# A change to a kernel

A Trainium2 kernel in Tile for eight cores. Each change is traced through the code before it is run; then its result is given, and at the end why.

## The inputs

From the reference program:

~~~python
kernel_name = 'mk_decoder_preln_d1_seqx_r4_195fe3'
~~~

The reference program's inputs, by name, type and shape, before any split over the cores:

~~~text
x: bfloat16 [16, 128, 1024]
ctx_4096: bfloat16 [16, 128, 1024]
L0_attn_Wq: bfloat16 [1024, 1024]
L0_attn_Wk: bfloat16 [1024, 256]
L0_attn_Wv: bfloat16 [1024, 256]
L0_attn_Wo: bfloat16 [1024, 1024]
L0_ffn_W_res: bfloat16 [16, 1024]
L0_ffn_W_pre: bfloat16 [4, 1024]
L0_ffn_W_post: bfloat16 [4, 1024]
L0_ffn_H_res_base: bfloat16 [4, 4]
L0_ffn_H_pre_base: bfloat16 [4]
L0_ffn_H_post_base: bfloat16 [4]
L0_ffn_gate: bfloat16 [1]
L0_ffn_W_branch: bfloat16 [256, 256]
~~~

## The kernel

This version passes the check below.

~~~python
import numpy as np
import ml_dtypes
from concourse import mybir
from concourse import replica_groups as rg
F32 = mybir.dt.float32
BF = mybir.dt.bfloat16
ALU = mybir.AluOpType
AF = mybir.ActivationFunctionType
X = mybir.AxisListType.X
NEG = -1.0e9
ATT = ((11500, 16000), (20500, 25000))
CTX = (8000, 18000)
CORES = [list(range(8))]
def input_shard_spec():
    s = (("core_a", "core_b", "hbm"), None, None)
    return {"x": s, "ctx_4096": s}
def _consts():
    n = 128
    t = np.arange(n)
    I = np.eye(n)
    def fwd(freqs, even):
        m = np.zeros((n, n))
        ang = 2 * np.pi * np.outer(t, freqs) / n
        m[:, :64] = np.cos(ang)
        m[:, 64:] = -np.sin(ang)
        if even:
            m[:, 64] = (-1.0) ** t
        return m
    fe = np.arange(64)
    fo = np.arange(64) + 0.5
    Fe, Fo = fwd(fe, True), fwd(fo, False)
    def inv(freqs, even, conj_first, scale):
        g1 = np.zeros((n, n))
        g2 = np.zeros((n, n))
        ang = 2 * np.pi * np.outer(freqs, t) / n
        c, s = np.cos(ang) * 2 / n, np.sin(ang) * 2 / n
        g1[:64], g1[64:] = c, c
        sgn = 1.0 if conj_first else -1.0
        g2[:64], g2[64:] = sgn * s, -sgn * s
        if even:
            g1[0] = 1.0 / n
            g1[64] = (-1.0) ** t / n
            g2[0] = 0
            g2[64] = 0
        return g1 * scale, g2 * scale
    G1, G2 = inv(fe, True, True, 1.0)
    Ge1, Ge2 = inv(fe, True, False, 0.5)
    Go1, Go2 = inv(fo, False, False, 0.5)
    D = I.copy()
    D[127, :] -= 1.0
    sel = np.zeros((n, n))
    sel[127, :] = 1.0
    R = np.zeros((n, n))
    for b in range(4):
        for d in range(16):
            R[b * 32 + d + 16, b * 32 + d] = -1.0
            R[b * 32 + d, b * 32 + d + 16] = 1.0
    invf = 1.0 / (500000.0 ** (np.arange(0, 32, 2) / 32.0))
    ang = np.outer(np.tile(invf, 8), t)
    cos, sin = np.cos(ang), np.sin(ang)
    mN = np.where(t[None, :] > t[:, None], NEG, 0.0)
    first = dict(ident=I, R=R, cos=cos, sin=sin)
    second = dict(mN=mN, DFe=D @ Fe, DFo=D @ Fo, Fe=Fe, Fo=Fo, G1=G1, G2=G2, Ge1=Ge1, Ge2=Ge2, Go1=Go1, Go2=Go2, sel=sel)
    return first, second
def kernel(tc, ins, outs):
    nc = tc.nc
    V, S, T, G = nc.vector, nc.scalar, nc.tensor, nc.gpsimd
    out = outs[0]
    first, second = _consts()
    pools = []
    def bfarr(d):
        return np.concatenate([d[k] for k in d], axis=1).astype(ml_dtypes.bfloat16)
    import contextlib
    with contextlib.ExitStack() as es:
        cp = es.enter_context(tc.sbuf_pool(name="cp", bufs=1))
        wk = es.enter_context(tc.sbuf_pool(name="wk", bufs=2))
        w8 = es.enter_context(tc.sbuf_pool(name="w8", bufs=8))
        w4 = es.enter_context(tc.sbuf_pool(name="w4", bufs=4))
        big = es.enter_context(tc.sbuf_pool(name="big", bufs=1))
        wqp = es.enter_context(tc.sbuf_pool(name="wqp", bufs=4))
        psB = es.enter_context(tc.psum_pool(name="psB", bufs=7))
        psX = es.enter_context(tc.psum_pool(name="psX", bufs=1))
        def pb(dt=F32):
            w = 512 if dt == F32 else 1024
            return psB.tile([128, w], dt, name="pb")
        def mm(o, l, r, start, stop, **kw):
            T.matmul(o, l, r, start=start, stop=stop, skip_group_check=True, **kw)
        S.preload_act_table_set("natural_log_exp_and_others")
        eps = cp.tile([128, 2], F32, name="eps")
        V.memset(eps[:, 0:1], 1e-5)
        V.memset(eps[:, 1:2], 1.1920929e-07)
        wz = cp.tile([128, 512], BF, name="wz")
        V.memset(wz[:], 1.0)
        x = cp.tile([128, 2, 1024], BF, name="x")
        for b in range(2):
            nc.sync.dma_start(x[:, b], ins["x"][b])
        cst1 = cp.tile([128, 128 * len(first)], BF, name="cst1")
        c1 = nc.inline_tensor(bfarr(first), name="cst_first")
        G.dma_start(cst1[:], c1[:, :])
        cst2 = cp.tile([128, 128 * len(second)], BF, name="cst2")
        c2 = nc.inline_tensor(bfarr(second), name="cst_second")
        C = {}
        for i, k in enumerate(first):
            C[k] = cst1[:, i * 128 : (i + 1) * 128]
        for i, k in enumerate(second):
            C[k] = cst2[:, i * 128 : (i + 1) * 128]
        ident = C["ident"]
        wkk = cp.tile([128, 8, 256], BF, name="wkk")
        nc.sync.dma_start(wkk[:], ins["L0_attn_Wk"][:, :].rearrange("(a p) n -> p a n", p=128))
        wv = cp.tile([128, 8, 256], BF, name="wv")
        nc.sync.dma_start(wv[:], ins["L0_attn_Wv"][:, :].rearrange("(a p) n -> p a n", p=128))
        wqv = ins["L0_attn_Wq"][:, :].rearrange("(a p) n -> p a n", p=128)
        wqs = []
        for a in range(4):
            wq = wqp.tile([128, 2, 1024], BF, name="wq")
            nc.sync.dma_start(wq[:], wqv[:, 2 * a : 2 * a + 2])
            wqs.append(wq)
        nc.sync.dma_start(cst2[:], c2[:, :])
        ctx = cp.tile([128, 2, 1024], BF, name="ctx")
        for b in range(2):
            nc.sync.dma_start(ctx[:, b], ins["ctx_4096"][b])
        wo = big.tile([128, 8, 1024], BF, name="wo", offset=0)
        wov = ins["L0_attn_Wo"][:, :].rearrange("(a p) n -> p a n", p=128)
        for a in range(2):
            nc.sync.dma_start(wo[:, 4 * a : 4 * a + 4], wov[:, 4 * a : 4 * a + 4])
        wb = cp.tile([128, 2, 256], BF, name="wb")
        nc.sync.dma_start(wb[:], ins["L0_ffn_W_branch"][:, :].rearrange("(a p) n -> p a n", p=128))
        wc = cp.tile([24, 1024], BF, name="wc")
        nc.sync.dma_start(wc[0:16], ins["L0_ffn_W_res"][:, :])
        nc.sync.dma_start(wc[16:20], ins["L0_ffn_W_pre"][:, :])
        nc.sync.dma_start(wc[20:24], ins["L0_ffn_W_post"][:, :])
        base = cp.tile([128, 25], BF, name="base")
        nc.sync.dma_start(base[:, 0:16], ins["L0_ffn_H_res_base"][:, :].flatten().partition_broadcast(128))
        nc.sync.dma_start(base[:, 16:20], ins["L0_ffn_H_pre_base"][:].partition_broadcast(128))
        nc.sync.dma_start(base[:, 20:24], ins["L0_ffn_H_post_base"][:].partition_broadcast(128))
        nc.sync.dma_start(base[:, 24:25], ins["L0_ffn_gate"][:].partition_broadcast(128))
        wq2 = big.tile([128, 8, 2, 4, 128], BF, name="wq2", offset=16384)
        vO = cp.tile([128, 2, 8, 40], BF, name="vO")
        G.memset(vO[:], 1.0)
        warm = pb()
        for _ in range(12):
            mm(warm[:], wz[:, 0:128], wz[:], True, True)
        def ln_stats(src, tag):
            st = wk.tile([128, 2, 6], F32, name="st")
            for h in range(2):
                V.bn_stats(st[:, h], src[:, 512 * h : 512 * h + 512])
            return ln_fin(st, tag)
        def ln_fin(st, tag):
            mv = wk.tile([128, 2], F32, name="mv")
            V.bn_aggr(mv[:], st[:])
            lv = wk.tile([128, 1], F32, name="lv")
            S.activation(lv[:], mv[:, 1:2], AF.Ln, bias=eps[:, 0:1])
            rs = wk.tile([128, 1], F32, name="rs" + tag)
            S.activation(rs[:], lv[:], AF.Exp, scale=-0.5)
            nmr = wk.tile([128, 1], F32, name="nmr" + tag)
            V.scalar_tensor_tensor(nmr[:], mv[:, 0:1], -1.0, rs[:], ALU.mult, ALU.mult)
            return mv, rs, nmr
        xT = cp.tile([128, 8, 2, 128], BF, name="xT")
        for b in range(2):
            mv, rs, nmr = ln_stats(x[:, b], "1")
            xh = wk.tile([128, 1024], BF, name="xh", tag="xh")
            V.tensor_scalar(xh[:], x[:, b], rs[:], nmr[:], ALU.mult, ALU.add)
            pt = pb(BF)
            for k in range(8):
                T.transpose(pt[:, 128 * k : 128 * k + 128], xh[:, 128 * k : 128 * k + 128], ident)
            (S.copy if b == 0 else V.tensor_copy)(xT[:, :, b], pt[:].rearrange("p (k t) -> p k t", k=8))
        for a in range(4):
            for i in range(2):
                for h in range(2):
                    V.tensor_copy(wq2[:, 2 * a + i, h].rearrange("p j (r d) -> p j r d", r=4), wqs[a][:, i, 512 * h : 512 * h + 512].rearrange("p (r j d) -> p j r d", r=4, j=4))
        cosb = C["cos"].unsqueeze(1).to_broadcast([128, 4, 128])
        sinb = C["sin"].unsqueeze(1).to_broadcast([128, 4, 128])
        qT = cp.tile([128, 8, 256], BF, name="qT")
        kT = cp.tile([128, 2, 256], BF, name="kT")
        def rope(pq, dst):
            qr = w4.tile([128, 512], BF, name="qr", tag="tq")
            S.copy(qr[:], pq[:])
            yield 700
            q3 = qr[:].rearrange("p (m t) -> p m t", t=128)
            qc = w4.tile([128, 512], BF, name="qc", tag="ta")
            qs = w4.tile([128, 512], BF, name="qs", tag="tb")
            V.tensor_tensor(qc[:].rearrange("p (m t) -> p m t", t=128), q3, cosb, op=ALU.mult)
            V.tensor_tensor(qs[:].rearrange("p (m t) -> p m t", t=128), q3, sinb, op=ALU.mult)
            yield 900
            pr = pb()
            mm(pr[:], ident, qc[:], True, False)
            mm(pr[:], C["R"], qs[:], False, True)
            yield 650
            S.copy(dst, pr[:].rearrange("p (m t) -> p m t", m=2))
        def t_k():
            pk = pb()
            for hf in range(2):
                for a in range(8):
                    mm(pk[:, 256 * hf : 256 * hf + 256], wkk[:, a, 128 * hf : 128 * hf + 128], xT[:, a].rearrange("p b t -> p (b t)"), a == 0, a == 7)
            yield 2300
            yield from rope(pk, kT[:])
        def t_q(m2):
            pq = pb()
            for mi in range(2):
                m = 2 * m2 + mi
                for a in range(8):
                    mm(pq[:, 256 * mi : 256 * mi + 256], wq2[:, a, m // 4, m % 4], xT[:, a].rearrange("p b t -> p (b t)"), a == 0, a == 7)
            yield 2300
            yield from rope(pq, qT[:, 2 * m2 : 2 * m2 + 2])
        def t_v():
            for b in range(2):
                pv = pb()
                for a in range(8):
                    mm(pv[:, 0:256], xT[:, a, b], wv[:, a], a == 0, a == 7)
                yield 1200
                S.copy(vO[:, b, :, 0:32], pv[:, 0:256].rearrange("p (g d) -> p g d", g=8))
        wcT = cp.tile([128, 8, 24], BF, name="wcT")
        g1 = cp.tile([128, 4], F32, name="g1")
        gi = cp.tile([128, 16], F32, name="gi")
        omg = cp.tile([128, 1], F32, name="omg")
        def t_wc():
            pw = pb(BF)
            for k in range(8):
                T.transpose(pw[:, 24 * k : 24 * k + 24], wc[0:24, 128 * k : 128 * k + 128], ident[0:24, 0:24])
            V.tensor_copy(wcT[:], pw[:, 0:192].rearrange("p (k n) -> p k n", k=8))
            V.tensor_scalar(g1[:, 0:1], base[:, 24:25], -80.0, None, ALU.max)
            S.activation(g1[:, 1:2], g1[:, 0:1], AF.Exp, scale=-1.0)
            V.tensor_scalar(g1[:, 2:3], g1[:, 1:2], 1.0, None, ALU.add)
            V.reciprocal(g1[:, 3:4], g1[:, 2:3])
            G.memset(gi[:], 0.0)
            V.tensor_scalar(omg[:], g1[:, 3:4], -1.0, 1.0, ALU.mult, ALU.add)
            for i in range(4):
                V.tensor_copy(gi[:, 5 * i : 5 * i + 1], omg[:])
            yield 500
        SC = 1.0 / np.sqrt(32.0)
        x1s, Hs = {}, {}
        mN = C["mN"].unsqueeze(1).to_broadcast([128, 4, 128])
        cxT = {b: wk.tile([128, 8, 128], BF, name="ctxT") for b in range(2)}
        def t_att(b, hf):
            bs = slice(128 * b, 128 * b + 128)
            ctxT = cxT[b]
            cx = w4.tile([128, 512], BF, name="cx", tag="tc")
            negm = w4.tile([128, 4, 4], BF, name="negm")
            pn = [pb() for r in range(4)]
            for r in range(4):
                mm(pn[r][:].rearrange("p (j k) -> p j k", j=4), ident, mN, True, False)
            for j in range(4):
                for r in range(4):
                    rs = slice(32 * r, 32 * r + 32)
                    mm(pn[r][:, 128 * j : 128 * j + 128], qT[rs, 4 * hf + j, bs], kT[rs, hf, bs], False, j == 3, tile_position=(32 * r, 0))
            yield 1700
            Pn, ptr, PTs = {}, {}, {}
            def red(r):
                V.tensor_reduce(negm[:, r], pn[r][:].rearrange("p (j k) -> p j k", j=4), axis=X, op=ALU.max, negate=True)
            def sub(r):
                mm(pn[r][:].rearrange("p (j k) -> p j k", j=4), ident, negm[:, r].unsqueeze(2).to_broadcast([128, 4, 128]), False, True)
            def ex(r):
                Pn[r] = w4.tile([128, 512], BF, name="Pn")
                S.activation(Pn[r][:], pn[r][:], AF.Exp, scale=SC)
            def tr(r):
                if r % 2 == 0:
                    ptr[r // 2] = pb(BF)
                for j in range(4):
                    o = 512 * (r % 2) + 128 * j
                    T.transpose(ptr[r // 2][:, o : o + 128], Pn[r][:, 128 * j : 128 * j + 128], ident)
            def ev(rp):
                PTs[rp] = w4.tile([128, 1024], BF, name="PT")
                S.copy(PTs[rp][:], ptr[rp][:])
            pcs = {}
            def av(rp):
                pcs[rp] = pb()
                for ri in range(2):
                    r = 2 * rp + ri
                    for j in range(4):
                        o = 33 * (4 * ri + j)
                        c = 512 * ri + 128 * j
                        mm(pcs[rp][:, o : o + 33], PTs[rp][:, c : c + 128], vO[:, b, 4 * hf + r, 0:33], True, True)
            def nrm(rp):
                pc3 = pcs[rp][:, 0:264].rearrange("p (e d) -> p e d", e=8)
                r8 = w4.tile([128, 8], F32, name="r8")
                V.reciprocal(r8[:], pc3[:, :, 32])
                c0 = 256 * rp
                V.tensor_tensor(cx[:, c0 : c0 + 256].rearrange("p (e d) -> p e d", e=8), pc3[:, :, 0:32], r8[:].unsqueeze(2).to_broadcast([128, 8, 32]), op=ALU.mult)
            red(0)
            yield 600
            red(1)
            sub(0)
            yield 600
            red(2)
            sub(1)
            ex(0)
            yield 600
            red(3)
            sub(2)
            ex(1)
            yield 100
            tr(0)
            yield 500
            sub(3)
            ex(2)
            yield 100
            tr(1)
            yield 500
            ev(0)
            yield 300
            ex(3)
            tr(2)
            yield 500
            av(0)
            yield 300
            tr(3)
            yield 300
            ev(1)
            nrm(0)
            yield 1100
            av(1)
            yield 400
            nrm(1)
            yield 700
            tp = pb(BF)
            for k in range(4):
                T.transpose(tp[:, 128 * k : 128 * k + 128], cx[:, 128 * k : 128 * k + 128], ident)
            yield 400
            S.copy(ctxT[:, 4 * hf : 4 * hf + 4].rearrange("p a q -> p (a q)"), tp[:, 0:512])
            yield 650
        def t_wo(b):
            ctxT = cxT[b]
            x1 = wk.tile([128, 1024], BF, name="x1")
            pxs = []
            st = wk.tile([128, 2, 6], F32, name="st")
            for h in range(2):
                sl = slice(512 * h, 512 * h + 512)
                px = psX.tile([128, 512], F32, name="px")
                pxs.append(px)
                for m in range(8):
                    mm(px[:], ctxT[:, m], wo[:, m, sl], m == 0, m == 7)
                    if m == 3:
                        yield 1000
                yield 1200
                V.tensor_tensor(x1[:, sl], px[:], x[:, b, sl], op=ALU.add)
                yield 100
                V.bn_stats(st[:, h], x1[:, sl])
            yield 1300
            mv, rs, nmr = ln_fin(st, "2")
            yield 1000
            x2h = wk.tile([128, 1024], BF, name="x2h")
            V.tensor_scalar(x2h[:], x1[:], rs[:], nmr[:], ALU.mult, ALU.add)
            x1s[b] = (x1, x2h)
            yield 600
        Vs = {}
        Vsp = [cp.tile([128, 2, 2, 1024], BF, name="Vsp%d" % b) for b in range(2)]
        for b in range(2):
            for h in range(2):
                for i, nm in enumerate(("Fe", "Fo")):
                    Vs[nm, b, h] = Vsp[b][:, i, 0, 512 * h : 512 * h + 512]
                    Vs[nm + "2", b, h] = Vsp[b][:, i, :, 512 * h : 512 * h + 512]
        def t_ctx(b):
            for h in range(2):
                for nm in ("Fe", "Fo"):
                    p = pb()
                    mm(p[:], C["D" + nm], ctx[:, b, 512 * h : 512 * h + 512], True, True)
                    yield 500
                    S.copy(Vs[nm, b, h], p[:])
                    yield 300
            nc.sync.dma_start(Vsp[b][0:64, :, 1], Vsp[b][64:128, :, 0])
            nc.sync.dma_start(Vsp[b][64:128, :, 1], Vsp[b][0:64, :, 0])
            yield 2500
        def t_xat(b, h):
            x1, x2h = x1s[b]
            sl = slice(512 * h, 512 * h + 512)
            A = w4.tile([128, 2, 512], BF, name="A", tag="ta")
            p = pb()
            mm(p[:], C["Fe"], x2h[:, sl], True, True)
            yield 450
            qf = w4.tile([128, 512], BF, name="qf", tag="tq")
            S.copy(qf[:], p[:])
            yield 650
            V.tensor_tensor(A[:], qf[:].unsqueeze(1).to_broadcast([128, 2, 512]), Vs["Fe2", b, h], op=ALU.mult)
            yield 800
            p = pb()
            for c in range(4):
                cs = slice(128 * c, 128 * c + 128)
                mm(p[:, cs], A[:, 0, cs], C["G1"], True, False)
                mm(p[:, cs], A[:, 1, cs], C["G2"], False, True)
            yield 750
            co = w4.tile([128, 4, 128], F32, name="co")
            S.copy(co[:].rearrange("p c l -> p (c l)"), p[:])
            yield 620
            T9 = w4.tile([128, 4, 9], F32, name="T9")
            R = w4.tile([128, 4, 128], F32, name="R")
            for c in range(4):
                V.max(T9[:, c, 0:8], co[:, c])
            yield 850
            for c in range(4):
                V.match_replace(R[:, c], T9[:, c, 0:8], co[:, c], -3.0e38)
            yield 850
            V.tensor_reduce(T9[:, :, 8], R[:], axis=X, op=ALU.max)
            yield 730
            d9 = w4.tile([128, 4, 9], F32, name="d9")
            V.tensor_tensor(d9[:], T9[:], T9[:, :, 0:1].to_broadcast([128, 4, 9]), op=ALU.subtract)
            yield 230
            e9 = w4.tile([128, 4, 9], F32, name="e9")
            S.activation(e9[:], d9[:], AF.Exp)
            yield 260
            s9 = w4.tile([128, 4], F32, name="s9")
            V.tensor_reduce(s9[:], e9[:], axis=X, op=ALU.add)
            yield 230
            l9 = w4.tile([128, 4], F32, name="l9")
            S.activation(l9[:], s9[:], AF.Ln)
            yield 240
            nb = w4.tile([128, 4], F32, name="nb")
            V.scalar_tensor_tensor(nb[:], T9[:, :, 0], -1.0, l9[:], ALU.mult, ALU.subtract)
            yield 200
            M = w4.tile([128, 4, 128], BF, name="M", tag="tm")
            V.tensor_tensor(M[:], co[:], T9[:, :, 8:9].to_broadcast([128, 4, 128]), op=ALU.is_ge)
            E = w4.tile([128, 4, 128], BF, name="E", tag="te")
            for c in range(4):
                S.activation(E[:, c], co[:, c], AF.Exp, bias=nb[:, c : c + 1])
            yield 1300
            W = w4.tile([128, 4, 128], BF, name="W", tag="tw")
            V.tensor_tensor(W[:], E[:], M[:], op=ALU.mult)
            yield 500
            pt = pb(BF)
            for c in range(4):
                T.transpose(pt[:, 128 * c : 128 * c + 128], W[:, c], ident)
            yield 400
            WT = w4.tile([128, 512], BF, name="WT", tag="tc")
            S.copy(WT[:], pt[:, 0:512])
            yield 650
            ps = []
            for f in ("e", "o"):
                p = pb()
                mm(p[:], C["F" + f], WT[:], True, True)
                ps.append(p)
            yield 600
            for fi, f in enumerate(("e", "o")):
                wf = w4.tile([128, 512], BF, name="wf", tag="tq")
                S.copy(wf[:], ps[fi][:])
                yield 550
                pr = w4.tile([128, 2, 512], BF, name="pr", tag="ta")
                V.tensor_tensor(pr[:], wf[:].unsqueeze(1).to_broadcast([128, 2, 512]), Vs["F" + f + "2", b, h], op=ALU.mult)
                if f == "e":
                    px = psX.tile([128, 512], F32, name="px")
                    mm(px[:], C["sel"], ctx[:, b, sl], True, False)
                    mm(px[:], ident, x1[:, sl], False, False)
                yield 600
                for i in (1, 2):
                    mm(px[:], C["G%s%d" % (f, i)], pr[:, i - 1], False, f == "o" and i == 2)
            yield 750
            if (b, "x2") not in Hs:
                Hs[b, "x2"] = wk.tile([128, 1024], BF, name="x2", tag="xh")
                Hs[b, "st"] = wk.tile([128, 2, 6], F32, name="st")
            S.copy(Hs[b, "x2"][:, sl], px[:])
            yield 650
            V.bn_stats(Hs[b, "st"][:, h], Hs[b, "x2"][:, sl])
            yield 700
        def t_ffa(b):
            x2 = Hs[b, "x2"]
            mv, rs, nmr = ln_fin(Hs[b, "st"], "3")
            x3 = wk.tile([128, 1024], BF, name="x3")
            V.tensor_scalar(x3[:], x2[:], rs[:], nmr[:], ALU.mult, ALU.add)
            yield 1500
            s3 = wk.tile([128, 4], F32, name="s3")
            V.scalar_tensor_tensor(s3[:, 0:1], mv[:, 1:2], rs[:], rs[:], ALU.mult, ALU.mult)
            S.activation(s3[:, 1:2], s3[:, 0:1], AF.Ln, bias=eps[:, 1:2])
            S.activation(s3[:, 2:3], s3[:, 1:2], AF.Exp, scale=-0.5)
            pt = pb(BF)
            for k in range(8):
                T.transpose(pt[:, 128 * k : 128 * k + 128], x3[:, 128 * k : 128 * k + 128], ident)
            yield 700
            x3T = wk.tile([128, 1024], BF, name="x3T", bufs=2)
            S.copy(x3T[:], pt[:])
            yield 1100
            pl = pb()
            for k in range(8):
                mm(pl[:, 0:24], x3T[:, 128 * k : 128 * k + 128], wcT[:, k], k == 0, k == 7)
            yield 350
            L = wk.tile([128, 24], F32, name="L")
            V.scalar_tensor_tensor(L[:], pl[:, 0:24], s3[:, 2:3], base[:, 0:24], ALU.mult, ALU.add)
            L44 = L[:, 0:16].rearrange("p (i j) -> p i j", i=4)
            yield 180
            rm = wk.tile([128, 6], F32, name="rm")
            V.tensor_reduce(rm[:], L[:].rearrange("p (i j) -> p i j", i=6), axis=X, op=ALU.max)
            yield 180
            Z1 = wk.tile([128, 24], F32, name="Z1")
            V.tensor_tensor(Z1[:].rearrange("p (i j) -> p i j", i=6), L[:].rearrange("p (i j) -> p i j", i=6), rm[:].unsqueeze(2).to_broadcast([128, 6, 4]), op=ALU.subtract)
            yield 180
            E1 = wk.tile([128, 24], F32, name="E1")
            S.activation(E1[:, 0:16], Z1[:, 0:16], AF.Exp, scale=10.0)
            S.activation(E1[:, 16:24], Z1[:, 16:24], AF.Exp)
            yield 180
            r1 = wk.tile([128, 6], F32, name="r1")
            V.tensor_reduce(r1[:], E1[:].rearrange("p (i j) -> p i j", i=6), axis=X, op=ALU.add)
            yield 180
            r2 = wk.tile([128, 6], F32, name="r2")
            V.reciprocal(r2[:], r1[:])
            yield 180
            cm = wk.tile([128, 4], F32, name="cm")
            V.tensor_reduce(cm[:], Z1[:, 0:16].rearrange("p (i j) -> p j i", i=4), axis=X, op=ALU.max)
            yield 180
            Z2 = wk.tile([128, 16], F32, name="Z2")
            Z24 = Z2[:].rearrange("p (i j) -> p i j", i=4)
            V.tensor_tensor(Z24, Z1[:, 0:16].rearrange("p (i j) -> p i j", i=4), cm[:].unsqueeze(1).to_broadcast([128, 4, 4]), op=ALU.subtract)
            yield 180
            E2 = wk.tile([128, 16], F32, name="E2")
            S.activation(E2[:], Z2[:], AF.Exp, scale=10.0)
            yield 180
            hpp = wk.tile([128, 8], F32, name="hpp")
            V.tensor_tensor(hpp[:].rearrange("p (i j) -> p i j", i=2), E1[:, 16:24].rearrange("p (i j) -> p i j", i=2), r2[:, 4:6].unsqueeze(2).to_broadcast([128, 2, 4]), op=ALU.mult)
            yield 180
            E3 = wk.tile([128, 16], F32, name="E3")
            V.tensor_tensor(E3[:].rearrange("p (i j) -> p i j", i=4), E2[:].rearrange("p (i j) -> p i j", i=4), r2[:, 0:4].unsqueeze(2).to_broadcast([128, 4, 4]), op=ALU.mult)
            yield 180
            c1 = wk.tile([128, 4], F32, name="c1")
            V.tensor_reduce(c1[:], E3[:].rearrange("p (i j) -> p j i", i=4), axis=X, op=ALU.add)
            yield 180
            c2 = wk.tile([128, 4], F32, name="c2")
            V.reciprocal(c2[:], c1[:])
            yield 180
            P = wk.tile([128, 16], F32, name="P")
            V.tensor_tensor(P[:].rearrange("p (i j) -> p i j", i=4), E3[:].rearrange("p (i j) -> p i j", i=4), c2[:].unsqueeze(1).to_broadcast([128, 4, 4]), op=ALU.mult)
            V.tensor_scalar(P[:], P[:], 1.0e-16, None, ALU.max)
            yield 180
            PI = wk.tile([128, 16], F32, name="PI")
            V.reciprocal(PI[:], P[:])
            P4 = P[:].rearrange("p (i j) -> p i j", i=4)
            PI4 = PI[:].rearrange("p (i j) -> p i j", i=4)
            yield 180
            rr = wk.tile([128, 4, 3], F32, name="rr")
            V.tensor_tensor(rr[:], P4[:, :, 0:3], PI4[:, :, 1:4], op=ALU.mult)
            rri = wk.tile([128, 3], F32, name="rri")
            V.tensor_tensor(rri[:], P4[:, 3, 1:4], PI4[:, 3, 0:3], op=ALU.mult)
            kr = wk.tile([128, 4, 4], F32, name="kr")
            kc = wk.tile([128, 4, 4], F32, name="kc")
            V.memset(kr[:], 0.0)
            V.memset(kc[:], 0.0)
            V.tensor_tensor(kr[:, :, 1:4], rr[:], rri[:].unsqueeze(1).to_broadcast([128, 4, 3]), op=ALU.mult)
            PT4 = P[:].rearrange("p (i j) -> p j i", i=4)
            PIT4 = PI[:].rearrange("p (i j) -> p j i", i=4)
            cc = wk.tile([128, 4, 3], F32, name="cc")
            V.tensor_tensor(cc[:], PT4[:, :, 0:3], PIT4[:, :, 1:4], op=ALU.mult)
            cci = wk.tile([128, 3], F32, name="cci")
            V.tensor_tensor(cci[:], PT4[:, 3, 1:4], PIT4[:, 3, 0:3], op=ALU.mult)
            V.tensor_tensor(kc[:, :, 1:4], cc[:], cci[:].unsqueeze(1).to_broadcast([128, 4, 3]), op=ALU.mult)
            vr = wk.tile([128, 4, 4], F32, name="vr")
            V.tensor_copy(vr[:], P4[:, 3].unsqueeze(1).to_broadcast([128, 4, 4]))
            ab = wk.tile([128, 8], F32, name="ab")
            V.tensor_scalar(ab[:, 0:4], PI4[:, :, 3], P[:, 15:16], None, ALU.mult)
            V.tensor_copy(ab[:, 4:8], PI4[:, 3, :])
            Hs[b] = [None, x3, P, kr, kc, vr, ab]
            Hs[b, "pp"] = (x2, hpp)
        def t_pp(b):
            x3 = Hs[b][1]
            x2, hpp = Hs[b, "pp"]
            dpre = wk.tile([128, 4, 128], BF, name="dpre")
            dpost = wk.tile([128, 4, 128], BF, name="dpost")
            for n in range(4):
                G.tensor_scalar(dpre[:, n], ident, hpp[:, n : n + 1], None, ALU.mult)
            for n in range(4):
                G.tensor_scalar(dpost[:, n], ident, hpp[:, 4 + n : 5 + n], None, ALU.mult)
            yield 5000
            pp = pb()
            for c in range(2):
                for n in range(4):
                    mm(pp[:, 128 * c : 128 * c + 128], x3[:, 256 * n + 128 * c : 256 * n + 128 * c + 128], dpre[:, n], n == 0, n == 3)
            yield 700
            xp = wk.tile([128, 256], BF, name="xp")
            S.copy(xp[:], pp[:, 0:256])
            yield 500
            py = pb()
            for c in range(2):
                mm(py[:, 0:256], xp[:, 128 * c : 128 * c + 128], wb[:, c], c == 0, c == 1)
            yield 600
            y = wk.tile([128, 256], BF, name="y")
            S.copy(y[:], py[:, 0:256])
            Hs[b][0] = (x2, dpost, y)
            yield 500
        def sink_step(b):
            px, x3, P, kr, kc, vr, ab = Hs[b]
            s1 = wk.tile([128, 4, 4], F32, name="s1")
            V.tensor_tensor_scan(s1[:].rearrange("p i j -> p (i j)"), kr[:].rearrange("p i j -> p (i j)"), vr[:].rearrange("p i j -> p (i j)"), initial=0.0, op0=ALU.mult, op1=ALU.add)
            ur = wk.tile([128, 4, 4], F32, name="ur")
            V.reciprocal(ur[:], s1[:, :, 3].unsqueeze(1).to_broadcast([128, 4, 4]))
            s2 = wk.tile([128, 4, 4], F32, name="s2")
            V.tensor_tensor_scan(s2[:].rearrange("p i j -> p (i j)"), kc[:].rearrange("p i j -> p (i j)"), ur[:].rearrange("p i j -> p (i j)"), initial=0.0, op0=ALU.mult, op1=ALU.add)
            vn = wk.tile([128, 4, 4], F32, name="vn")
            V.reciprocal(vn[:], s2[:, :, 3].unsqueeze(1).to_broadcast([128, 4, 4]))
            Hs[b][5] = vn
            Hs[b, "u"] = ur
        def ffn_b(b):
            px, x3, P, kr, kc, vr, ab = Hs[b]
            ur = Hs[b, "u"]
            uv = wk.tile([128, 8], F32, name="uv")
            V.tensor_tensor(uv[:, 0:4], ur[:, 0], ab[:, 0:4], op=ALU.mult)
            V.tensor_tensor(uv[:, 4:8], vr[:, 0], ab[:, 4:8], op=ALU.mult)
            H = wk.tile([128, 4, 4], F32, name="H")
            V.tensor_tensor(H[:], P[:].rearrange("p (i j) -> p i j", i=4), uv[:, 0:4].unsqueeze(2).to_broadcast([128, 4, 4]), op=ALU.mult)
            H2 = wk.tile([128, 4, 4], F32, name="H2")
            V.tensor_tensor(H2[:], H[:], uv[:, 4:8].unsqueeze(1).to_broadcast([128, 4, 4]), op=ALU.mult)
            H3 = wk.tile([128, 16], F32, name="H3")
            V.scalar_tensor_tensor(H3[:], H2[:].rearrange("p i j -> p (i j)"), g1[:, 3:4], gi[:], ALU.mult, ALU.add)
            x2, dpost, y = px
            for h in range(2):
                po = pb()
                mm(po[:], ident, x2[:, 512 * h : 512 * h + 512], True, False)
                for i in (2 * h, 2 * h + 1):
                    mm(po[:, 256 * (i % 2) : 256 * (i % 2) + 256], dpost[:, i], y[:], False, False)
                for i in (2 * h, 2 * h + 1):
                    cs = slice(256 * (i % 2), 256 * (i % 2) + 256)
                    dg = w4.tile([128, 4, 128], BF, name="dg", tag="tm")
                    if i == 3:
                        for j in range(4):
                            S.activation(dg[:, j], ident, AF.Copy, scale=H3[:, 4 * i + j : 4 * i + j + 1])
                    else:
                        (G if i == 1 else V).tensor_tensor(dg[:], ident.unsqueeze(1).to_broadcast([128, 4, 128]), H3[:, 4 * i : 4 * i + 4].unsqueeze(2).to_broadcast([128, 4, 128]), op=ALU.mult)
                    for j in range(4):
                        mm(po[:, cs], dg[:, j], x3[:, 256 * j : 256 * j + 256], False, j == 3)
                S.copy(mine[(b, h)][:], po[:])
        mine = {(b, h): cp.tile([128, 512], BF, name="mine%d%d" % (b, h)) for b in range(2) for h in range(2)}
        def t_sink(b):
            for it in range(49):
                sink_step(b)
                yield 1010
        def t_ffb(b):
            ffn_b(b)
            yield 3000
        tasks = {}
        def task(name, gen, deps=(), at=0):
            tasks[name] = [gen, list(deps), at]
        task("k", t_k())
        task("v", t_v(), at=2300)
        for m2 in range(4):
            task("q%d" % m2, t_q(m2), at=2300 * (m2 + 2))
        task("wc", t_wc(), at=20000)
        for b in range(2):
            for hf in range(2):
                task("att%d%d" % (b, hf), t_att(b, hf), ["k", "v", "q%d" % (2 * hf), "q%d" % (2 * hf + 1)], at=ATT[b][hf])
            task("ctx%d" % b, t_ctx(b), at=CTX[b])
            task("wo%d" % b, t_wo(b), ["att%d0" % b, "att%d1" % b])
        for b in range(2):
            for h in range(2):
                task("xat%d%d" % (b, h), None, ["wo%d" % b, "ctx%d" % b])
                tasks["xat%d%d" % (b, h)].append((t_xat, (b, h), 2500 * h))
            task("ffa%d" % b, None, ["xat%d0" % b, "xat%d1" % b])
            tasks["ffa%d" % b].append((t_ffa, (b,), 0))
            task("pp%d" % b, None, ["ffa%d" % b, "wc"])
            tasks["pp%d" % b].append((t_pp, (b,), 0))
            task("sink%d" % b, None, ["ffa%d" % b])
            tasks["sink%d" % b].append((t_sink, (b,), 0))
            task("ffb%d" % b, None, ["sink%d" % b, "pp%d" % b])
            tasks["ffb%d" % b].append((t_ffb, (b,), 0))
        done, run, seq = {}, [], 0
        while tasks or run:
            for name in list(tasks):
                t = tasks[name]
                if all(d in done for d in t[1]):
                    vt = max([t[2]] + [done[d] for d in t[1]])
                    gen = t[0]
                    if len(t) > 3:
                        gen = t[3][0](*t[3][1])
                        vt += t[3][2]
                    run.append([vt, seq, name, gen])
                    seq += 1
                    del tasks[name]
            run.sort(key=lambda r: (r[0], r[1]))
            r = run[0]
            dt = next(r[3], None)
            if dt is None:
                done[r[2]] = r[0]
                run.pop(0)
            else:
                r[0] += dt
        every = big.tile([128, 8, 2, 1024], BF, name="every", offset=0)
        orr = out[:, :, :].rearrange("(r b) p n -> b p r n", b=2)
        pieces = [(b, h) for b in range(2) for h in range(2)]
        with tc.collective(replica_groups=CORES, shared_outs=[every[:]], sems=4) as cc:
            for arm in tc.SwitchCoreId([mybir.EngineType.Pool, mybir.EngineType.SP], n=128):
                rank = arm.logical % 8
                dst = rg.logical_to_physical_core_id(arm.logical - rank, arm.node_id_4)
                peer = rg.CoreAddress.from_physical(dst)
                mask = rg.get_dma_mask_from_physical(arm.pa.phys, dst)
                for k, (b, h) in enumerate(pieces):
                    sl = slice(512 * h, 512 * h + 512)
                    cc.remote_dma(every[:, rank, b, sl], mine[b, h][:], remote_sem=cc.sems[k], pid=peer.pnc, routing_id=peer.rid, dma_engine_mask=mask)
                    if rank == 0:
                        n = sum(bin(rg.get_dma_mask_from_physical(rg.logical_to_physical_core_id(arm.logical + r, arm.node_id_4), dst)).count("1") for r in range(8))
                        cc.wait_inc(cc.sems[k], n, acquire=[every[:, :, b, sl]])
                        nc.sync.dma_start(orr[b][:, :, sl], every[:, :, b, sl])
~~~

## The check

Each version is built for the chip and then run in the instruction-level simulator with its race detector on. The run must end, and the outputs must be finite and agree with the reference within bounds. A version can fail by a data race, a semaphore race, a deadlock, NaN or inf, wrong values, a read of memory that it has not written, or a refusal by the build. The simulator fills memory that was never written with NaN and refuses most reads of bytes that still belong to an earlier tile. Tile gives a tile its slot at its first write; tiles of one tag take their slots in the order in which the code first writes them, while other ready work may be reordered; a deadlock over slots is found when the kernel is built.

## Change 1, to the kernel above

~~~diff
--- before.py
+++ after.py
@@ -8,7 +8,7 @@
 AF = mybir.ActivationFunctionType
 X = mybir.AxisListType.X
 NEG = -1.0e9
-ATT = ((11500, 16000), (20500, 25000))
+ATT = ((11500, 16000), (20000, 24000))
 CTX = (8000, 18000)
 CORES = [list(range(8))]
 def input_shard_spec():
@@ -59,8 +59,17 @@
     ang = np.outer(np.tile(invf, 8), t)
     cos, sin = np.cos(ang), np.sin(ang)
     mN = np.where(t[None, :] > t[:, None], NEG, 0.0)
+    mC = np.zeros((n, 4, n))
+    for rho in range(4):
+        for a in range(4):
+            mC[32 * rho : 32 * rho + 32, a] = mN[32 * a : 32 * a + 32]
+    mC = mC.reshape(n, 4 * n)
+    s4 = np.zeros((n, 4))
+    for rho in range(4):
+        for j in range(4):
+            s4[32 * rho + j, j] = 1.0
     first = dict(ident=I, R=R, cos=cos, sin=sin)
-    second = dict(mN=mN, DFe=D @ Fe, DFo=D @ Fo, Fe=Fe, Fo=Fo, G1=G1, G2=G2, Ge1=Ge1, Ge2=Ge2, Go1=Go1, Go2=Go2, sel=sel)
+    second = dict(mC=mC, DFe=D @ Fe, DFo=D @ Fo, Fe=Fe, Fo=Fo, G1=G1, G2=G2, Ge1=Ge1, Ge2=Ge2, Go1=Go1, Go2=Go2, sel=sel, s4=s4)
     return first, second
 def kernel(tc, ins, outs):
     nc = tc.nc
@@ -94,16 +103,17 @@
         x = cp.tile([128, 2, 1024], BF, name="x")
         for b in range(2):
             nc.sync.dma_start(x[:, b], ins["x"][b])
-        cst1 = cp.tile([128, 128 * len(first)], BF, name="cst1")
+        cst1 = cp.tile([128, sum(v.shape[1] for v in first.values())], BF, name="cst1")
         c1 = nc.inline_tensor(bfarr(first), name="cst_first")
         G.dma_start(cst1[:], c1[:, :])
-        cst2 = cp.tile([128, 128 * len(second)], BF, name="cst2")
+        cst2 = cp.tile([128, sum(v.shape[1] for v in second.values())], BF, name="cst2")
         c2 = nc.inline_tensor(bfarr(second), name="cst_second")
         C = {}
-        for i, k in enumerate(first):
-            C[k] = cst1[:, i * 128 : (i + 1) * 128]
-        for i, k in enumerate(second):
-            C[k] = cst2[:, i * 128 : (i + 1) * 128]
+        for tl, dd in ((cst1, first), (cst2, second)):
+            o = 0
+            for k, v in dd.items():
+                C[k] = tl[:, o : o + v.shape[1]]
+                o += v.shape[1]
         ident = C["ident"]
         wkk = cp.tile([128, 8, 256], BF, name="wkk")
         nc.sync.dma_start(wkk[:], ins["L0_attn_Wk"][:, :].rearrange("(a p) n -> p a n", p=128))
@@ -229,16 +239,22 @@
             yield 500
         SC = 1.0 / np.sqrt(32.0)
         x1s, Hs = {}, {}
-        mN = C["mN"].unsqueeze(1).to_broadcast([128, 4, 128])
+        nms = []
+        for k in range(2):
+            nm = cp.tile([128, 4, 32], BF, name="negm%d" % k)
+            G.memset(nm[:], 0.0)
+            nms.append(nm)
         cxT = {b: wk.tile([128, 8, 128], BF, name="ctxT") for b in range(2)}
         def t_att(b, hf):
             bs = slice(128 * b, 128 * b + 128)
             ctxT = cxT[b]
             cx = w4.tile([128, 512], BF, name="cx", tag="tc")
-            negm = w4.tile([128, 4, 4], BF, name="negm")
+            negm = nms[hf]
             pn = [pb() for r in range(4)]
-            for r in range(4):
-                mm(pn[r][:].rearrange("p (j k) -> p j k", j=4), ident, mN, True, False)
+            for a in range(4):
+                for r in range(4):
+                    rs = slice(32 * r, 32 * r + 32)
+                    mm(pn[r][32 * a : 32 * a + 32].rearrange("p (j k) -> p j k", j=4), ident[rs, rs], C["mC"][rs, 128 * a : 128 * a + 128].unsqueeze(1).to_broadcast([32, 4, 128]), True, False, tile_position=(32 * r, 32 * a))
             for j in range(4):
                 for r in range(4):
                     rs = slice(32 * r, 32 * r + 32)
@@ -246,9 +262,7 @@
             yield 1700
             Pn, ptr, PTs = {}, {}, {}
             def red(r):
-                V.tensor_reduce(negm[:, r], pn[r][:].rearrange("p (j k) -> p j k", j=4), axis=X, op=ALU.max, negate=True)
-            def sub(r):
-                mm(pn[r][:].rearrange("p (j k) -> p j k", j=4), ident, negm[:, r].unsqueeze(2).to_broadcast([128, 4, 128]), False, True)
+                V.tensor_reduce(negm[:, r, 0:4], pn[r][:].rearrange("p (j k) -> p j k", j=4), axis=X, op=ALU.max, negate=True)
             def ex(r):
                 Pn[r] = w4.tile([128, 512], BF, name="Pn")
                 S.activation(Pn[r][:], pn[r][:], AF.Exp, scale=SC)
@@ -276,35 +290,38 @@
                 V.reciprocal(r8[:], pc3[:, :, 32])
                 c0 = 256 * rp
                 V.tensor_tensor(cx[:, c0 : c0 + 256].rearrange("p (e d) -> p e d", e=8), pc3[:, :, 0:32], r8[:].unsqueeze(2).to_broadcast([128, 8, 32]), op=ALU.mult)
-            red(0)
-            yield 600
-            red(1)
-            sub(0)
-            yield 600
-            red(2)
-            sub(1)
+            for r in range(4):
+                red(r)
+            yield 2600
+            tn = pb(BF)
+            T.transpose(tn[:, 0:128], negm[:].rearrange("p r c -> p (r c)"), ident)
+            yield 300
+            nT = w4.tile([128, 128], BF, name="nT")
+            S.copy(nT[:], tn[:, 0:128])
+            yield 350
+            for r in range(4):
+                rs = slice(32 * r, 32 * r + 32)
+                mm(pn[r][:].rearrange("p (j k) -> p j k", j=4), nT[rs], C["s4"][rs].unsqueeze(2).to_broadcast([32, 4, 128]), False, True, tile_position=(32 * r, 0))
+            yield 550
             ex(0)
-            yield 600
-            red(3)
-            sub(2)
+            yield 500
             ex(1)
             yield 100
             tr(0)
-            yield 500
-            sub(3)
+            yield 400
             ex(2)
             yield 100
             tr(1)
-            yield 500
+            yield 400
             ev(0)
             yield 300
+            tr(2)
+            yield 600
             ex(3)
-            tr(2)
-            yield 500
             av(0)
-            yield 300
+            yield 600
             tr(3)
-            yield 300
+            yield 350
             ev(1)
             nrm(0)
             yield 1100
~~~

### Trace

1. The diff, hunk by hunk.
- `ATT`: batch 1 start times 20500, 25000 become 20000, 24000. This moves the issue order of `pb` tiles.
- `_consts`: `mN` is replaced by `mC` [128,512]; `s4` [128,4] is added to `second`.
- `cst1`, `cst2`, `C`: widths and offsets now follow each array's shape.
- `nms`: two `cp` tiles [128,4,32] bf16, zeroed by GpSimd.
- `t_att` head: `negm = nms[hf]`; 4 mask matmuls become 16 tiles of 32×32 into `pn[r]`.
- `red` writes `negm[:, r, 0:4]`; `sub` is removed.
- `t_att` body: new PSUM tile `tn` (tag `pb`, pool `psB`, 7 slots), new `nT` in `w4`, four matmuls into `pn[r]`, new yields.

2. Constants. `cst1` stays 4×128 = 512 wide. `cst2` is 512 + 11×128 + 4 = 1924 columns: `mC` at 0:512, `DFe` at 512, `sel` at 1792, `s4` at 1920:1924. The running `o` follows the same dict order as `bfarr`, and `nc.sync.dma_start(cst2[:], c2[:, :])` writes all of it.

3. Mask matmuls. For a=0, r=0: stationary `ident[0:32, 0:32]`, moving `mC[0:32, 0:128]` = `mN[0:32]`, output `pn[0][0:32]`. For a=2, r=1: `ident[32:64, 32:64]`, `mC[32:64, 256:384]` = `mN[64:96]`, output `pn[1][64:96]`, position (32,64). For a=3, r=3: `mN[96:128]` into `pn[3][96:128]`, position (96,96). Operand start partitions match the row position and the output start matches the column position, as the Trainium skill's page "TensorE: Matmul & The Clock Gate" requires.
Does `start=True` on a later `a` clear the bits of an earlier one? The Trainium skill's page "PSUM — Partial Sum Buffer" limits the zero region to the bank times the quadrants written. Each (r, a) starts its own quadrant once, over all 512 columns, so the score matmuls add everywhere.
Do two row tiles write one bank? Mask, score and the new subtraction matmuls into `pn[r]` all use row position `32 * r`; each bank has one row tile.

4. The subtraction. `G.memset(nm[:], 0.0)` writes columns 4:32 before the transpose reads `negm[:]` whole; `red` fills 0:4. The transpose gives `tn[32r+c, p] = negm[p, r, c]`, 128 bf16 columns from offset 0, all written before `S.copy(nT[:], tn[:, 0:128])`. Then out[p, j, k] = Σc `nT[32r+c, p]`·`s4[32r+c, j]` = `negm[p, r, j]`, the value the removed `sub` added. The arithmetic is unchanged.
`nms[0]` is shared by att00 and att10; its order in the program is set in step 5: att00's transpose at 15800 precedes att10's `red` at 21700. For `nms[1]`: 20350 before 25700. Tile orders those accesses.

5. What the removal of `sub` changes. Formerly `pn[r]` was released by `red`, `sub`, `ex`, none of which takes a `pb` slot. Now `ex(r)` follows the matmul reading `nT`, which follows the copy from `tn = pb(BF)`. No `pn` of a task is released until that task has obtained a fifth slot. `pb` names both dtypes `"pb"`, so they share one tag and seven 2 KiB slots.
Virtual times. `t_q` lasts 2300+700+900+650 = 4550. q0 ends 9150, q1 11450, q2 13750, q3 (start 11500) 16050.
Starts: att00 max(11500, 11450) = 11500; att01 max(16000, 16050) = 16050; att10 20000; att11 24000.
Offsets in `t_att`: `pn` 0, `red` 1700, `tn` 4300, `nT` 4600, subtraction 4950, `ex(0)` 5500, `ex(1)` 6000, `tr(0)` 6100, `ex(2)` 6500, `ev(0)` 7000, `tr(2)` 7300, `ex(3)` and `av(0)` 7900, `tr(3)` 8500, `ev(1)` and `nrm(0)` 8850.

6. First overlap, att00 with att01. Is att00's `tn` written before att01's `pn`? It is at 11500+4300 = 15800, ahead of 16050. At 15800 the holders are four `pn` and q3's `pr` (15400), so `tn` is the sixth. At 16050 `pr` is released by q3's last copy; att00 holds five, att01's `pn[0]`, `pn[1]` take the two free slots. `pn[2]` waits for the `nT` copy, which releases `tn`. `pn[3]` waits for att00's `ex(0)`; the subtraction matmuls before it are not first writes of a `pb` tile and may be moved ahead. This overlap resolves.

7. Between 16050 and 20000. First writes of `pb` in order: att00 `ptr[0]` 17600, ctx1 `p` 18000, ctx1 `p` and att00 `ptr[1]` 18800, `pcs[0]` 19400, ctx1 `p` 19600. att01 holds four slots throughout. The other three turn over: `ex(0..3)` of att00 use the four `Pn` slots, `ev(0)` frees `ptr[0]`, each ctx `p` is freed by its `S.copy`. `ptr[1]` is freed by `tr(3)`, `ev(1)`, and `pcs[0]` by `nrm(0)`, none needing a new `pb`. At best three slots are free.

8. Second overlap, att01 with att10. Is att01's `tn` written before att10's `pn`? att01's `tn` is at 16050+1700+2600 = 20350; att10 starts at 20000, since its dependencies k, v, q0, q1 are done by 11450. The loop `for a in range(4): for r in range(4)` makes the first writes of att10's `pn[0..3]` in its first four matmuls, all ahead of att01's `tn` in tag order.
Slots: att01's four `pn` plus att10's `pn[0]`, `pn[1]`, `pn[2]` fill seven. att10's `pn[3]` needs an eighth.
Who can release one? att01's `pn[r]` needs its `ex(r)`, which needs `nT`, which needs `tn`, whose first write must come after that of att10's `pn[3]`. att10's `pn[0..2]` need att10's own `tn` at 24300, later still. No other tile holds a slot. The wait is circular, and reordering other ready work does not alter the order of first writes within the tag. With the nominal 16000 start the `tn` would be at 20300, also after 20000.

9. Remaining places. att11 at 24000 meets att10's `tn` at 24300 in the same way, a second cycle that is not reached. `nT` has four slots and one short use per task. SBUF growth is small: 388 more columns in `cst2`, 512 B for `nms`, 1 KiB for `nT`. The broadcast moving operands are bf16 in SBUF with 512 output columns, one bank; GpSimd touches only SBUF.

10. Weighing. Values, written bytes, accumulation bits and row-tile banks all close in steps 2 to 4. The slot cycle of step 8 follows from the printed times and the seven slots of `psB`, and holds on every schedule. A refusal of the 32×32 tile positions would be met earlier, but the printed operands satisfy the stated rule. The forecast is a deadlock over `pb` slots, reported when the kernel is built.

Verdict before the run: it deadlocks (chance of passing: 6 in 100).

### Result

The version deadlocked.

~~~text
concourse.bass_interp.DeadlockException: Deadlock detected!
Tile every_2366 (needed by I-2368, InstRemoteDMABroadcastHostgenTriggerAnt from kernel.py::688) is waiting for a slot of tag 'offset=0 bytes=32768 bufs=1 align_bytes=32' of pool 'big' (bufs=1); live tiles on the bytes of that tag's free slots: wo_146.
Tile pb_585 (needed by I-589, InstMatmult from kernel.py::96) is waiting for a slot of tag 'pb' (without tag= or offset=, a tile's tag is its name) of pool 'psB' (bufs=7); all of that tag's slots are held by pb_470, pb_471, pb_472, pb_473, pb_582, pb_583, pb_584.
If the tiles on a line above must be live at the same time, raise bufs= for their tag or give some of them another tag.
If tiles on the same bytes must be live at the same time, give one of them other bytes, for example with offset= or a larger ring window.
Core 0, ins I-593, InstMatmult from kernel.py::96 deadlocked waiting for instruction I-589, InstMatmult from kernel.py::96 to start in instruction I-593
Core 0, ins I-597, InstMatmult from kernel.py::96 deadlocked waiting for instruction I-589, InstMatmult from kernel.py::96 to start in instruction I-597
~~~

## Trying a fix

Step 8, repeated by step 9: `pb_470` to `pb_473` are att01's `pn`, `pb_582` to `pb_584` att10's `pn[0..2]`, and `pb_585` (I-589) its `pn[3]`. `every_2366` waits on `wo_146` only as a consequence. The `ATT` line puts both starts before the preceding `tn`; both must follow it.

~~~diff
--- before.py
+++ after.py
@@ -9,5 +9,5 @@
 X = mybir.AxisListType.X
 NEG = -1.0e9
-ATT = ((11500, 16000), (20000, 24000))
+ATT = ((11500, 16000), (20400, 24800))
 CTX = (8000, 18000)
 CORES = [list(range(8))]
~~~

att01's `tn` at 20350 now precedes att10's `pn` at 20400, and att10's `tn` at 24700 precedes att11's at 24800. Each task's four `pn` then drain through `ex`, since the previous task's `ptr` tiles already have slots. While a task awaits its `tn`, three slots rotate for the others. Batch 1 trails batch 0 by 8750 instead of 8950. The remaining risk is a race or a wrong value around the 32x32 tiles, hidden until now. Chance of passing: 87 in 100.

The patched version passed the check.

The pass confirms that starts of 20400 and 24800 end the deadlock and that no hidden fault shows; the version was not run on a chip. It cures the fault, giving up 400 and 800 units of the earlier starts. "both must follow it" is too strong: a `tn` outside the tag `pb` would also break this circle, but `psB` and `psX` already take all eight PSUM banks, so it would need one of theirs, and no run tried it. "8750 instead of 8950" holds for the second halves (att11 against att01); the first halves are 8900 apart instead of 9000. The margins are only 50 and 100.

## Why change 1 failed

The deciding rule is Tile's: tiles of one tag are first written in code order, so a `tn` issued after the next task's `pn` cannot take a slot before them, however the other work is reordered. Before the change `red`, `sub` and `ex` released `pn[r]` without a further `pb` slot, so a later task's `pn` could wait for an earlier task's `pn` without a circle.

On a chip. The build stops while the instructions are being ordered, so no program exists and nothing reaches a chip.

The trace in hindsight. Steps 5 and 8 decided it, and they hold. The failing run settles the doubt in step 10: no refusal of the 32×32 tile positions came first. The pass also covers what the deadlock had hidden, the constants, written bytes and accumulation bits of steps 2 to 4. The second cycle of step 9 never showed as a message of its own; the patched version removes it together with the first, so no run tested it alone.

To carry over. When a change makes the release of pooled tiles depend on a new tile of the same tag, list that tag's first writes in code order across overlapping tasks. At each one, check that the held tiles plus the newcomer fit in `bufs`, or that some holder can be released without a later first write.
